# A change to a kernel

A Trainium2 kernel in raw Bass. Each change is traced through the code before it is run; then its result is given, and at the end why.

## The inputs

From the reference program:

~~~python
kernel_name = 'mk_macaron_d1_jaxref_r8_72aaf0'
_drawn_inputs = setup_inputs
def setup_inputs(seed: int=0):
    np.random.seed(seed)
    _w = jnp.asarray
    def _L0_attn_setup():
        import jax, jax.numpy as jnp
        import numpy as np
        N_HEADS = 16
        ROPE_BASE = 10000.0
        def _rope(x):
            B, L, H, Dh = x.shape
            half = Dh // 2
            inv_freq = 1.0 / ROPE_BASE ** (jnp.arange(0, half, dtype=jnp.float32) / half)
            ang = jnp.arange(L, dtype=jnp.float32)[:, None] * inv_freq[None, :]
            cos = jnp.concatenate([jnp.cos(ang), jnp.cos(ang)], axis=-1).astype(x.dtype)
            sin = jnp.concatenate([jnp.sin(ang), jnp.sin(ang)], axis=-1).astype(x.dtype)
            cos = cos[None, :, None, :]
            sin = sin[None, :, None, :]
            x1, x2 = (x[..., :half], x[..., half:])
            rot = jnp.concatenate([-x2, x1], axis=-1)
            return x * cos + rot * sin
        key = jax.random.key(seed)
        k1, k2, k3 = jax.random.split(key, 3)
        B, L, D = (2, 256, 128)
        x = jax.random.normal(k1, (B, L, D), dtype=jnp.float32)
        w_qkv = jax.random.normal(k2, (3 * D, D), dtype=jnp.float32) * D ** (-0.5)
        w_out = jax.random.normal(k3, (D, D), dtype=jnp.float32) * D ** (-0.5)
        return {'x': x, 'w_qkv': w_qkv, 'w_out': w_out}
    _L0_attn_in = _L0_attn_setup()
    def _L0_ffn_setup():
        import jax, jax.numpy as jnp
        import numpy as np
        B, S, D, E, F = (2, 256, 128, 14, 256)
        key = jax.random.key(seed)
        k = jax.random.split(key, 4)
        h = jax.random.normal(k[0], (B, S, D), dtype=jnp.float32)
        router_w = jax.random.normal(k[1], (D, E), dtype=jnp.float32) * 0.02
        w1 = jax.random.uniform(k[2], (E, D, F), dtype=jnp.float32, minval=-1.0, maxval=1.0) * float(np.sqrt(6.0 / D))
        w2 = jax.random.uniform(k[3], (E, F, D), dtype=jnp.float32, minval=-1.0, maxval=1.0) * float(np.sqrt(6.0 / F))
        b1 = jnp.zeros((E, F), dtype=jnp.float32)
        b2 = jnp.zeros((E, D), dtype=jnp.float32)
        return {'h': h, 'router_w': router_w, 'w1': w1, 'b1': b1, 'w2': w2, 'b2': b2}
    _L0_ffn_in = _L0_ffn_setup()
    _d = {'L0_attn_x': _L0_attn_in['x'], 'L0_attn_w_qkv': _L0_attn_in['w_qkv'], 'L0_attn_w_out': _L0_attn_in['w_out'], 'L0_ffn_router_w': _L0_ffn_in['router_w'], 'L0_ffn_w1': _L0_ffn_in['w1'], 'L0_ffn_b1': _L0_ffn_in['b1'], 'L0_ffn_w2': _L0_ffn_in['w2'], 'L0_ffn_b2': _L0_ffn_in['b2']}
    _x0 = _d['L0_attn_x']
    _d['L0_attn_x'] = jax.random.normal(jax.random.fold_in(jax.random.key(seed), 1), (4, 1024, 128), dtype=_x0.dtype)
    del _x0
    return _d
def setup_inputs(seed=0):
    import zlib
    import numpy as np
    out = dict(_drawn_inputs(seed))
    spreads = {'L0_ffn_b1': (0.0, 0.711), 'L0_ffn_b2': (0.0, 0.684)}
    factors = {}
    for name, (base, spread) in spreads.items():
        noise = np.random.default_rng([zlib.crc32(name.encode()), seed]).standard_normal(out[name].shape)
        drawn = base * np.exp(spread * noise) if base else spread * noise
        out[name] = jnp.asarray(drawn.astype(out[name].dtype))
    for name, factor in factors.items():
        out[name] = (out[name] * factor).astype(out[name].dtype)
    return out
~~~

## The kernel

This version passes the check below. Parts that the changes do not touch are left out, as marked.

~~~python
import concourse.bass as bass
from concourse import mybir
from contextlib import ExitStack
FP32 = mybir.dt.float32
BF16 = mybir.dt.bfloat16
ALU = mybir.AluOpType
ACT = mybir.ActivationFunctionType
AX = mybir.AxisListType
P = 128
B, L, D = 4, 1024, 128
H, DH = 16, 8
LT = L // P
HALF = 512
NC = L // HALF
# ... lines 15 to 17 left out
SCALE = float(DH) ** -0.5
STACK = 9 * DH
SHIFT = 96
KROWS = SHIFT + 3
SLOTS = 4
# ... lines 23 to 35 stand in the diff
        self.nc, self.ctx = nc, ctx
    def sb(self, name, shape, dt=FP32):
        return self.ctx.enter_context(self.nc.sbuf_tensor(name, shape, dt))
    def ps(self, name, shape, dt=FP32):
        return self.ctx.enter_context(self.nc.psum_tensor(name, shape, dt))
    def sem(self, name):
        return self.ctx.enter_context(self.nc.semaphore(name))
def over_batches(eng, batch):
    batch(0)
    with eng.Fori(1, B) as b:
        batch(b)
def wait_past(eng, sem, value):
    if not isinstance(value, int) or value > 0:
        eng.wait_ge(sem, value)
def setup_stage(nc, mem, x, w_qkv, w_out, cos, sin, consts):
    m = mem
    s_id = m.sem("identity_made")
    s_ld = m.sem("weights_loaded")
    s_x = m.sem("x_loaded")
    s_tr = m.sem("weights_transposed")
    s_ev = m.sem("weights_copied")
# ... lines 57 to 63 stand in the diff
        def _(sp):
            sp.dma_start(wraw[:, 0:3, :], w_qkv.rearrange("(t p) d -> p t d", p=P)).then_inc(s_ld, 16)
            sp.dma_start(wraw[:, 3, :], w_out).then_inc(s_ld, 16)
            sp.dma_start(m.cos[:, :], cos).then_inc(s_x, 16)
            sp.dma_start(m.sin[:, :], sin).then_inc(s_x, 16)
            sp.dma_start(m.x[:, :, :, :], x.rearrange("b (i p) d -> p b i d", p=P)).then_inc(s_x, 16)
            sp.dma_start(m.consts[:, :], consts).then_inc(s_x, 16)
            sp.wait_ge(s_zero, 1)
            zeros = m.probs[:, 0:1, 0, 0:D].to_broadcast([P, BLOCKS, D])
            sp.dma_start(m.slots_in.rearrange("n p d -> p n d"), zeros).then_inc(s_x, 16)
            sp.wait_ge(s_x, 80)
        @block.gpsimd
        def _(pool):
            pool.memset(m.ident[:, :], 0.0).then_inc(s_id, 1)
            pool.wait_ge(s_id, 1)
            pool.affine_select(out=m.ident[:, :], in_=m.ident[:, :], compare_op=ALU.not_equal, fill=1.0,
                               base=0, pattern=[[-1, P]], channel_multiplier=1).then_inc(s_id, 1)
            pool.wait_ge(s_id, 2)
            pool.tensor_copy(m.ident_bf[:, :], m.ident[:, :]).then_inc(s_id, 1)
# ... lines 83 to 88 left out
            pool.memset(m.ones_bf[:, :], 1.0).then_inc(s_set, 1)
            pool.wait_ge(s_set, 6)
            pool.affine_select(out=m.upper[:, :], in_=m.ones_bf[:, :], compare_op=ALU.is_ge, fill=0.0,
                               base=0, pattern=[[1, P]], channel_multiplier=-1).then_inc(s_set, 1)
# ... lines 93 to 95 left out
        def _(dve):
            dve.memset(m.probs[:, 0, 0, 0:D], 0.0).then_inc(s_zero, 1)
            dve.memset(m.ones[:, :], 1.0)
            dve.memset(m.zeros[:, :], 0.0)
            for s in range(4):
                dve.memset(m.qs[64:96, s, :, :], 0.0)
                dve.memset(m.ks[64:96, s, :, :], 0.0)
                last = dve.memset(m.ks[SHIFT:KROWS, s, :, :], 1.0)
            last.then_inc(s_neg, 1)
            dve.wait_ge(s_ev, 1)
            for half, src, sign in ((0, 1, -1.0), (1, 0, 1.0)):
                for n in range(2):
                    o = m.wrT[:, n, :].rearrange("p (h s d) -> p h s d", s=2, d=DH // 2)[:, :, half, :]
                    i = m.wT[:, n, :].rearrange("p (h s d) -> p h s d", s=2, d=DH // 2)[:, :, src, :]
                    last = dve.tensor_scalar(o, i, sign, None, ALU.mult)
            last.then_inc(s_neg, 1)
            dve.wait_ge(s_neg, 2)
        @block.tensor
        def _(pe):
            pe.wait_ge(s_ld, 32)
            pe.wait_ge(s_id, 2)
            for t in range(4):
                last = pe.transpose(tp[0][:, t * P:(t + 1) * P], wraw[:, t, :], m.ident[:, :])
            last.then_inc(s_tr, 1)
        @block.scalar
        def _(act):
            act.wait_ge(s_tr, 1)
            act.activation(m.wT[:, :, :], tp[0][:, :].rearrange("p (t d) -> p t d", t=4), ACT.Copy).then_inc(s_ev, 1)
            act.wait_ge(s_ev, 1)
def layer_norm_stats(dve, m, stats_done, step):
    for t in range(TILES):
        dve.bn_stats(m.stats[:, t, :], m.x[:, t // LT, t % LT, :]).then_inc(stats_done, 1)
    dve.wait_ge(stats_done, TILES)
    mean0, dev0, mean1, dev1 = (m.stats[:, :, n] for n in (1, 2, 4, 5))
    s, d, v, q = (m.ln_tmp[:, n, :] for n in range(4))
    dve.tensor_tensor(s, mean0, mean1, ALU.add).then_inc(step, 1)
    dve.tensor_tensor(d, mean0, mean1, ALU.subtract).then_inc(step, 1)
    dve.tensor_tensor(v, dev0, dev1, ALU.add).then_inc(step, 1)
    dve.wait_ge(step, 2)
    dve.tensor_tensor(q, d, d, ALU.mult).then_inc(step, 1)
    dve.tensor_scalar(m.mean[:, :], s, 0.5, None, ALU.mult).then_inc(step, 1)
    dve.wait_ge(step, 4)
    dve.scalar_tensor_tensor(out=d, in0=q, scalar=D / 4.0, in1=v, op0=ALU.mult, op1=ALU.add).then_inc(step, 1)
    dve.wait_ge(step, 6)
    dve.tensor_scalar(m.veps[:, :], d, 1.0 / D, EPS, ALU.mult, ALU.add).then_inc(step, 1)
# ... lines 141 to 143 left out
def normalise(dve, m, b, xn, xn_done):
    for i in range(LT):
        t = b * LT + i
        dve.tensor_scalar(xn[:, i, :], m.x[:, b, i, :], m.mean[:, bass.ds(t, 1)], m.rstd[:, bass.ds(t, 1)],
                          ALU.subtract, ALU.mult).then_inc(xn_done, 1)
def ffn_stage(nc, mem, name, w1, b1, w2, b2, router):
    m = mem
    sem = lambda s: m.sem(f"{name}_{s}")
    stats_done, ln_step = sem("stats_done"), sem("ln_step")
# ... lines 153 to 177 stand in the diff
            sp.dma_start(m.router[:, :], router).then_inc(router_loaded, 16)
            sp.dma_start(m.b1_rows[:, :], b1.rearrange("e (c p) -> (e c) p", p=P)).then_inc(bias_loaded, 16)
            sp.dma_start(m.wx[:, :, W1:W1 + F], w1.rearrange("e p f -> p e f")).then_inc(w_loaded, 16)
            for c in range(FC):
# ... lines 182 to 219 stand in the diff
        def _(act):
# ... lines 221 to 385 stand in the diff
                    t = LT * b + i
                    dve.scalar_tensor_tensor(out=m.x[:, b, i, :], in0=m.rows[:, b, i, :], scalar=m.half_p[:, t:t + 1],
                                             in1=m.x[:, b, i, :], op0=ALU.mult, op1=ALU.add).then_inc(combined, 1)
            dve.wait_ge(combined, TILES)
def project_stage(nc, mem):
# ... lines 391 to 394 left out
    xn_done = m.sem("xn_done")
    xn_turned = m.sem("xn_turned")
# ... lines 397 to 410 left out
    with nc.Block() as block:
        @block.vector
        def _(dve):
            layer_norm_stats(dve, m, stats_done, ln_step)
            dve.wait_ge(rstd_done, 1)
            def batch(b):
                wait_past(dve, xn_turned, NC * b)
                normalise(dve, m, b, m.xn, xn_done)
                for c in range(NC):
                    dve.wait_ge(proj_done, b * NC + c + 1)
                    wait_past(dve, roped, (b * NC + c) * 2)
                    cs = slice(c * HALF, (c + 1) * HALF)
                    for n in range(2):
                        dve.tensor_tensor(m.tcos[:, n, :], banks[c][2 * n], m.cos[:, cs], ALU.mult).then_inc(scaled, 1)
                        dve.tensor_tensor(m.tsin[:, n, :], banks[c][2 * n + 1], m.sin[:, cs], ALU.mult).then_inc(scaled, 1)
                    for n in range(2):
                        dve.wait_ge(scaled, (b * NC + c) * 4 + 2 * n + 2)
                        wait_past(dve, lo_done, (b * NC + c) * 2)
                        dve.tensor_tensor(m.roped[:, n, :], m.tcos[:, n, :], m.tsin[:, n, :], ALU.add).then_inc(roped, 1)
                for c in range(NC):
                    dve.wait_ge(v_done, b * NC + c + 1)
                    dve.tensor_copy(m.v[:, b, 4 * c:4 * c + 4, :], banks[0][c].rearrange("p (t d) -> p t d", d=D)).then_inc(v_kept, 1)
            over_batches(dve, batch)
        @block.tensor
        def _(pe):
            def batch(b):
                for c in range(NC):
                    pe.wait_ge(xn_done, b * LT + 4 * c + 4)
                    wait_past(pe, scaled, b * 8)
                    for t in range(4):
                        last = pe.transpose(m.st[c][:, t * P:(t + 1) * P], m.xn[:, 4 * c + t, :], m.ident[:, :])
                    last.then_inc(xn_turned, 1)
                for c in range(NC):
# ... lines 444 to 446 left out
                    for n in range(2):
                        pe.matmul(banks[c][2 * n], m.wT[:, n, :], m.xnT[:, cs], start=True, stop=True)
                        last = pe.matmul(banks[c][2 * n + 1], m.wrT[:, n, :], m.xnT[:, cs], start=True, stop=True)
                    last.then_inc(proj_done, 1)
                pe.wait_ge(scaled, b * 8 + 4)
                for c in range(NC):
                    for t in range(4):
                        i = 4 * c + t
                        last = pe.matmul(banks[0][c][:, t * P:(t + 1) * P], m.xnT[:, i * P:(i + 1) * P], m.wT[:, 2, :],
# ... lines 456 to 459 left out
        def _(act):
            def batch(b):
                for c in range(NC):
                    act.wait_ge(xn_turned, b * NC + c + 1)
                    wait_past(act, v_done, b * NC)
                    act.activation(m.xnT[:, c * HALF:(c + 1) * HALF], m.st[c][:, :], ACT.Copy).then_inc(xnT_done, 1)
                wait_past(act, stored, b * STORES)
                for c in range(NC):
                    cs = slice(c * HALF, (c + 1) * HALF)
                    for n in range(2):
                        k = 2 * c + n + 1
                        act.wait_ge(roped, b * 4 + k)
                        act.activation(m.parts[:, n, 0, cs], m.roped[:, n, :], ACT.Copy).then_inc(hi_done, 1)
                    for n in range(2):
                        k = 2 * c + n + 1
                        act.wait_ge(rest1, b * 4 + k)
                        act.activation(m.parts[:, n, 1, cs], m.rest[:, n, :], ACT.Copy).then_inc(mid_done, 1)
            over_batches(act, batch)
        @block.gpsimd
        def _(pool):
            layer_norm_roots(pool, m, ln_step, rstd_done)
            def batch(b):
                for c in range(NC):
                    cs = slice(c * HALF, (c + 1) * HALF)
                    for n in range(2):
                        k = 2 * c + n + 1
                        pool.wait_ge(hi_done, b * 4 + k)
                        wait_past(pool, lo_done, b * 4 + 2 * c)
                        pool.tensor_tensor(m.rest[:, n, :], m.roped[:, n, :], m.parts[:, n, 0, cs], ALU.subtract).then_inc(rest1, 1)
                    for n in range(2):
                        k = 2 * c + n + 1
                        pool.wait_ge(mid_done, b * 4 + k)
                        pool.tensor_tensor(m.parts[:, n, 2, cs], m.rest[:, n, :], m.parts[:, n, 1, cs], ALU.subtract).then_inc(lo_done, 1)
# ... lines 493 to 495 left out
            def batch(b):
                sp.wait_ge(lo_done, b * 4 + 4)
                sp.wait_ge(mid_done, b * 4 + 4)
                sp.wait_ge(hi_done, b * 4 + 4)
                for part in range(3):
                    for copy in range(3):
                        sp.dma_start(m.q_store(b, part, copy), m.parts[:, 0, part, :]).then_inc(stored, 16)
                    sp.dma_start(m.k_store(b, part), m.parts[:, 1, part, :]).then_inc(stored, 16)
            over_batches(sp, batch)
            sp.wait_ge(stored, B * STORES)
def attention_stage(nc, mem):
# ... lines 507 to 548 left out
        kind, ahead, j = turn
# ... lines 550 to 569 left out
        kind, ahead, j = turn
# ... lines 571 to 678 left out
    with nc.Block() as block:
# ... lines 680 to 711 left out
        def _(pool):
# ... lines 713 to 716 left out
            def split_maxima(b, u):
                g = NG * b + u
                mx = m.maxima[:, u % 2, :]
# ... lines 720 to 753 left out
def output_stage(nc, mem):
    m = mem
    turned = m.sem("attn_turned")
    kept = m.sem("attnT_kept")
    out_done = m.sem("out_projected")
    added = m.sem("x_added")
    with nc.Block() as block:
        @block.tensor
        def _(pe):
            for b in range(B):
                for c in range(NC):
                    wait_past(pe, kept, NC * b)
                    for t in range(4):
                        last = pe.transpose(m.st[c][:, t * P:(t + 1) * P], m.attn[:, b, 4 * c + t, :], m.ident[:, :])
                    last.then_inc(turned, 1)
                for c in range(NC):
                    pe.wait_ge(kept, NC * b + c + 1)
                    wait_past(pe, added, NC * b)
                    for t in range(4):
                        last = pe.matmul(m.av[c][:, t * P:(t + 1) * P], m.xnT[:, (4 * c + t) * P:(4 * c + t + 1) * P],
                                         m.wT[:, 3, :], start=True, stop=True)
                    last.then_inc(out_done, 1)
        @block.scalar
        def _(act):
            for b in range(B):
                for c in range(NC):
                    act.wait_ge(turned, NC * b + c + 1)
                    wait_past(act, out_done, NC * b)
                    act.activation(m.xnT[:, c * HALF:(c + 1) * HALF], m.st[c][:, :], ACT.Copy).then_inc(kept, 1)
        @block.vector
        def _(dve):
            for b in range(B):
                for c in range(NC):
                    dve.wait_ge(out_done, NC * b + c + 1)
                    xs = m.x[:, b, 4 * c:4 * c + 4, :]
                    dve.tensor_tensor(xs, m.av[c][:, :].rearrange("p (t d) -> p t d", d=D), xs, ALU.add).then_inc(added, 1)
            dve.wait_ge(added, NC * B)
def program(nc, x, w_qkv, w_out, router, w1, b1, w2, b2, cos, sin, consts, out):
    with ExitStack() as ctx:
# ... lines 793 to 807 left out
        m.ident = m.sb("identity", [P, P])
        m.ident_bf = m.sb("identity_bf", [P, P], BF16)
        m.wT = m.sb("w_transposed", [P, 4, D])
        m.wrT = m.sb("w_rotated", [P, 2, D])
        m.cos = m.sb("rope_cos", [P, L])
        m.sin = m.sb("rope_sin", [P, L])
        m.stats = m.sb("ln_stats", [P, TILES, 6])
        m.ln_tmp = m.sb("ln_steps", [P, 4, TILES])
        m.mean = m.sb("ln_mean", [P, TILES])
# ... lines 817 to 823 stand in the diff
        m.vgroup = m.sb("v_group", [P, 2, LT, GH, 32])
        m.maxima = m.sb("maxima", [P, 2, GH * LT])
        m.mneg = m.sb("maxima_negated", [P, GH * LT])
        m.zeros = m.sb("zeros", [P, GH * LT])
# ... lines 828 to 834 stand in the diff
        m.av = [m.ps(f"av{i}", [P, HALF]) for i in range(2)]
        shared = m.sb("shared", [P, SHARED])
        at = [0]
        def take(n):
            at[0] += n
            assert at[0] <= SHARED
            return shared[:, at[0] - n:at[0]]
        m.probs = take(2 * GH * L).rearrange("p (s h t) -> p s h t", s=2, h=GH)
        m.v = take(B * LT * D).rearrange("p (b i d) -> p b i d", b=B, i=LT)
        m.parts = take(3 * L).bitcast(BF16).rearrange("p (n i t) -> p n i t", n=2, i=3)
        m.xn = m.probs[:, 0, 0, :].rearrange("p (i d) -> p i d", d=D)
        m.tcos = m.probs[:, 0, 1, :].rearrange("p (n t) -> p n t", n=2)
        m.tsin = m.probs[:, 0, 2, :].rearrange("p (n t) -> p n t", n=2)
        m.roped = m.probs[:, 0, 3, :].rearrange("p (n t) -> p n t", n=2)
# ... lines 849 to 859 stand in the diff
        m.b1_rows = m.sb("b1_rows", [E * FC, P])
        m.rt = [m.sb(f"routing{i}", [P, TILES, E]) for i in range(5)]
        m.choice = m.sb("choice", [P, TILES, E], BF16)
# ... lines 863 to 872 stand in the diff
        m.block_f = m.sb("block_count", [1, BLOCKS])
        m.block_e = m.sb("block_experts", [1, BLOCKS], mybir.dt.int32)
        m.psum_e = m.sb("exp_sums", [P, TILES])
        m.half_p = m.sb("half_probability", [P, TILES])
        m.slots_in = nc.dram_tensor("slots_in", (BLOCKS, P, D), FP32, kind="Internal").ap()
        m.slots_out = nc.dram_tensor("slots_out", (BLOCKS, P, D), FP32, kind="Internal").ap()
        setup_stage(nc, m, x, w_qkv, w_out, cos, sin, consts)
        ffn_stage(nc, m, "ffn1", w1, b1, w2, b2, router)
        project_stage(nc, m)
        attention_stage(nc, m)
        output_stage(nc, m)
        ffn_stage(nc, m, "ffn2", w1, b1, w2, b2, router)
        s_out = m.sem("out_stored")
        with nc.Block() as block:
# ... lines 887 to 890 left out
def rope_tables():
    import numpy as np
    half = DH // 2
    inv = (np.float32(1.0) / np.power(np.float32(10000.0), np.arange(half, dtype=np.float32) / np.float32(half))).astype(np.float32)
    ang = (np.arange(L, dtype=np.float32)[:, None] * inv[None, :]).astype(np.float32)
    cos = np.concatenate([np.cos(ang), np.cos(ang)], axis=-1).astype(np.float32).T
    sin = np.concatenate([np.sin(ang), np.sin(ang)], axis=-1).astype(np.float32).T
# ... lines 898 to 904 stand in the diff
    import numpy as _np
    import concourse.bacc as _bacc
    from concourse import mybir as _mybir
    from concourse.bass_utils import run_bass_kernel_spmd as _run
    nc = _bacc.Bacc("TRN2", target_bir_lowering=False, num_devices=1)
    arrays, args = {}, []
    cos, sin = rope_tables()
    given = [(n, inputs[n]) for n in _INS] + [("rope_cos", cos), ("rope_sin", sin), ("shape_constants", shape_constants())]
    for name, a in given:
        a = _np.ascontiguousarray(a)
        arrays[f"in_{name}_dram"] = a
        args.append(nc.dram_tensor(f"in_{name}_dram", a.shape, _mybir.dt.from_np(a.dtype), kind="ExternalInput").ap())
# ... lines 917 to 920 left out
~~~

## The check

Each version is built for the chip and then run in the instruction-level simulator with its race detector on. The run must end, and the outputs must be finite and agree with the reference within bounds. A version can fail by a data race, a semaphore race, a deadlock, NaN or inf, wrong values, a read of memory that it has not written, or a refusal by the build. The simulator fills memory that was never written with NaN and refuses most reads of bytes that still belong to an earlier tile.

## Change 1, to the kernel above

~~~diff
--- before.py
+++ after.py
@@ -23,13 +23,16 @@
 E, F = 14, 256
 FC = F // P
 TILES = B * LT
-BLOCKS = TILES + E - 1
-RING = 3
+HT = TILES // 2
+RING = 5
+ROUNDS = 2 * -(-(HT + E - 1) // RING)
+BLOCKS = ROUNDS * RING
+HB = BLOCKS // 2
 W1, B1 = 0, F
 W2 = B1 + FC
 B2 = W2 + FC * D
 WX = B2 + D
-assert BLOCKS % RING == 0
+assert ROUNDS % 4 == 0
 SHARED = 2 * GH * L + B * LT * D + 3 * L
 class Memory:
     def __init__(self, nc, ctx):
@@ -57,7 +60,7 @@
     s_neg = m.sem("weights_rotated")
     s_set = m.sem("constants_set")
     s_zero = m.sem("zeros_made")
-    wraw = m.sb("w_raw", [P, 4, D])
+    wraw = m.xnT[:, 0:4 * D].rearrange("p (t d) -> p t d", t=4)
     tp = m.st
     with nc.Block() as block:
         @block.sync
@@ -153,25 +156,36 @@
     rstd_done, xn_done = sem("rstd_done"), sem("xn_done")
     router_loaded, bias_loaded, w_loaded = sem("router_loaded"), sem("bias_loaded"), sem("experts_loaded")
     bias_turned, bias_kept = sem("bias_turned"), sem("bias_kept")
-    turned, kept, copied = sem("xn_turned"), sem("xnT_kept"), sem("xn_copied")
+    turned, kept = sem("xn_turned"), sem("xnT_kept")
     logits_done = sem("logits_done")
     r = sem("routing_step")
     exped, prefixed, placed = sem("router_exp"), sem("prefixed"), sem("slots_placed")
     scattered = sem("rows_scattered")
     gathered = [sem(f"rows_gathered{b}") for b in range(B)]
-    block_loaded = [sem(f"block{i}_loaded") for i in range(RING)]
-    block_stored = [sem(f"block{i}_stored") for i in range(RING)]
+    round_loaded = [sem(f"round{i}_loaded") for i in range(2)]
+    round_stored = [sem(f"round{i}_stored") for i in range(2)]
     block_turned, block_kept = sem("block_turned"), sem("block_kept")
     w_copied = sem("block_weights_copied")
     hidden_done, gelu_done = sem("hidden_done"), sem("gelu_done")
     y_done, y_kept = sem("y_done"), sem("y_kept")
     combined = sem("combined")
     xs, ys = m.slots_in, m.slots_out
+    CHUNKS = TILES // 4
+    CHOICE, SHIFTED, ROUTING = 5, 6, 23
+    UP, DOWN = 2, 4
     logits = m.av[0][:, 0:TILES * E].rearrange("p (t e) -> p t e", e=E)
-    prefix = m.mx[0][:, 0:TILES * E].rearrange("p (t e) -> p t e", e=E)
-    totals = m.mx[0][:, HALF:HALF + TILES * E].rearrange("p (t e) -> p e t", e=E)
-    own = [m.st[0][:, :], m.st[1][:, :], m.mx[0][:, 0:HALF]]
-    yb = [m.av[0][:, 0:D], m.av[1][:, 0:D], m.mx[1][:, 0:D]]
+    own = [m.st[0][:, :], m.st[1][:, :], m.mx[0][:, 0:HALF], m.mx[0][:, HALF:], m.mx[1][:, 0:HALF]]
+    yb = [m.av[0][:, 0:D], m.av[1][:, 0:D], m.mx[1][:, HALF:HALF + D]]
+    yb = [yb[i % 3] for i in range(RING)]
+    assert len(own) == RING
+    def blocks(eng, step):
+        for k in range(2 * RING):
+            step(k, k)
+        with eng.Fori(1, BLOCKS // (2 * RING)) as it:
+            for i in range(2 * RING):
+                step(it * 2 * RING + i, i)
+    def late(k, n):
+        return not isinstance(k, int) or k >= n
     with nc.Block() as block:
         @block.sync
         def _(sp):
@@ -182,38 +196,35 @@
                 sp.dma_start(m.wx[:, :, W2 + c * D:W2 + (c + 1) * D],
                              w2[:, c * P:(c + 1) * P, :].rearrange("e p d -> p e d")).then_inc(w_loaded, 16)
             sp.dma_start(m.wx[:, :, B2:B2 + D], b2.unsqueeze(0).to_broadcast([P, E, D])).then_inc(w_loaded, 16)
-            sp.wait_ge(scattered, 16 * TILES)
-            def load(j, i):
-                sp.dma_start(m.xblk[:, i, :], xs[j, :, :]).then_inc(block_loaded[i], 16)
-            def store(j, i):
-                sp.wait_ge(y_kept, j + 1)
-                sp.dma_start(ys[j, :, :], m.yblk[:, i, :]).then_inc(block_stored[i], 16)
-            for i in range(RING):
-                load(i, i)
-            with sp.Fori(0, BLOCKS // RING - 1) as it:
-                for i in range(RING):
-                    sp.wait_ge(block_turned, it * RING + i + 1)
-                    load(it * RING + RING + i, i)
-                    store(it * RING + i, i)
-            for i in range(RING):
-                store(BLOCKS - RING + i, i)
-            for i in range(RING):
-                sp.wait_ge(block_stored[i], 16 * (BLOCKS // RING))
+            def load(n):
+                sp.dma_start(m.xblk[:, n % 2, :, :], xs[n * RING:(n + 1) * RING, :, :].rearrange("n p d -> p n d"))\
+                    .then_inc(round_loaded[n % 2], 16)
+            sp.wait_ge(scattered, 16 * HT)
+            load(0)
+            load(1)
+            for n in range(ROUNDS):
+                if n + 2 < ROUNDS:
+                    if n + 2 == ROUNDS // 2:
+                        sp.wait_ge(scattered, 16 * TILES)
+                    sp.wait_ge(block_turned, RING * (n + 1))
+                    load(n + 2)
+                sp.wait_ge(y_kept, RING * (n + 1))
+                sp.dma_start(ys[n * RING:(n + 1) * RING, :, :].rearrange("n p d -> p n d"), m.yblk[:, n % 2, :, :])\
+                    .then_inc(round_stored[n % 2], 16)
+            for i in range(2):
+                sp.wait_ge(round_stored[i], 16 * ROUNDS // 2)
         @block.gpsimd
         def _(pool):
             layer_norm_roots(pool, m, ln_step, rstd_done)
-            def batch(b):
-                pool.wait_ge(xn_done, b * LT + LT)
-                pool.tensor_copy(m.rows[:, b, :, :], m.fxn[:, :, :]).then_inc(copied, 1)
-            over_batches(pool, batch)
-            pool.wait_ge(placed, 1)
-            pool.wait_ge(copied, B)
             for t in range(TILES):
+                if t % HT == 0:
+                    pool.wait_ge(placed, t // HT + 1)
                 pool.indirect_dma_start(xs.rearrange("n p d -> (n p) d"), bass.IndirectOffsetOnAxis(m.slot_i[:, t:t + 1], 0),
                                         m.rows[:, t // LT, t % LT, :], None).then_inc(scattered, 16)
-            for i in range(RING):
-                pool.wait_ge(block_stored[i], 16 * (BLOCKS // RING))
             for t in range(TILES):
+                if t % HT == 0:
+                    for i in range(2):
+                        pool.wait_ge(round_stored[i], 16 * (ROUNDS // 4) * (t // HT + 1))
                 pool.indirect_dma_start(m.rows[:, t // LT, t % LT, :], None, ys.rearrange("n p d -> (n p) d"),
                                         bass.IndirectOffsetOnAxis(m.slot_i[:, t:t + 1], 0)).then_inc(gathered[t // LT], 16)
         @block.scalar
@@ -221,165 +232,187 @@
             act.wait_ge(bias_turned, 1)
             act.activation(m.wx[:, :, B1:B1 + FC], m.av[1][:, 0:E * FC].rearrange("p (e c) -> p e c", c=FC),
                            ACT.Copy).then_inc(bias_kept, 1)
-            def batch(b):
-                for c in range(NC):
-                    act.wait_ge(turned, NC * b + c + 1)
-                    wait_past(act, logits_done, NC * b)
-                    act.activation(m.xnT[:, c * HALF:(c + 1) * HALF], m.st[c][:, :], ACT.Copy).then_inc(kept, 1)
-            over_batches(act, batch)
-            act.wait_ge(r, 6)
-            act.activation(m.rt[3][:, :, :], m.rt[2][:, :, :], ACT.Exp).then_inc(exped, 1)
-            def gelu(j, i):
-                act.wait_ge(hidden_done, j + 1)
+            for h in range(2):
+                for c in range(h * CHUNKS // 2, (h + 1) * CHUNKS // 2):
+                    act.wait_ge(turned, c + 1)
+                    wait_past(act, logits_done, c - 3)
+                    act.activation(m.fxnT[:, c % 4, :], m.st[c % 2][:, :], ACT.Copy).then_inc(kept, 1)
+                act.wait_ge(r, h * ROUTING + SHIFTED)
+                ts = slice(h * HT, (h + 1) * HT)
+                act.activation(m.rt[3][:, ts, :], m.rt[2][:, ts, :], ACT.Exp).then_inc(exped, 1)
+            def gelu(k, i):
+                act.wait_ge(hidden_done, k + 1)
+                if late(k, RING):
+                    act.wait_ge(y_done, k - RING + 1)
                 for c in range(FC):
                     last = act.activation(m.hid[:, i, c, :], own[i][:, P * (c + 1):P * (c + 2)], ACT.Gelu,
                                           bias=m.wblk[:, i, B1 + c:B1 + c + 1])
                 last.then_inc(gelu_done, 1)
-            for i in range(RING):
-                gelu(i, i)
-            with act.Fori(1, BLOCKS // RING) as it:
-                for i in range(RING):
-                    gelu(it * RING + i, i)
+            def step(k, n):
+                act.wait_ge(block_turned, k + 1)
+                act.activation(m.xT[:, n % RING, :], own[n % RING][:, 0:P], ACT.Copy).then_inc(block_kept, 1)
+                if late(k, UP):
+                    gelu(k - UP, (n - UP) % RING)
+            blocks(act, step)
+            for k in range(BLOCKS - UP, BLOCKS):
+                gelu(k, k % RING)
         @block.tensor
         def _(pe):
             pe.wait_ge(bias_loaded, 16)
             pe.transpose(m.av[1][:, 0:E * FC], m.b1_rows[:, :], m.ident[0:E * FC, 0:E * FC]).then_inc(bias_turned, 1)
             pe.wait_ge(router_loaded, 16)
-            def batch(b):
-                for c in range(NC):
-                    pe.wait_ge(xn_done, LT * b + 4 * c + 4)
-                    wait_past(pe, kept, NC * b)
+            def chunk_logits(c):
+                pe.wait_ge(kept, c + 1)
+                for t in range(4):
+                    last = pe.matmul(logits[:, 4 * c + t, :], m.fxnT[:, c % 4, t * P:(t + 1) * P], m.router[:, :],
+                                     start=True, stop=True)
+                last.then_inc(logits_done, 1)
+            for h in range(2):
+                chunks = range(h * CHUNKS // 2, (h + 1) * CHUNKS // 2)
+                for c in chunks:
+                    pe.wait_ge(xn_done, 4 * c + 4)
+                    wait_past(pe, kept, c - 1)
                     for t in range(4):
-                        last = pe.transpose(m.st[c][:, t * P:(t + 1) * P], m.fxn[:, 4 * c + t, :], m.ident[:, :])
+                        last = pe.transpose(m.st[c % 2][:, t * P:(t + 1) * P], m.rows[:, c * 4 // LT, (4 * c + t) % LT, :],
+                                            m.ident[:, :])
                     last.then_inc(turned, 1)
-                for c in range(NC):
-                    pe.wait_ge(kept, NC * b + c + 1)
-                    for t in range(4):
-                        i = 4 * c + t
-                        last = pe.matmul(logits[:, b * LT + i, :], m.xnT[:, i * P:(i + 1) * P], m.router[:, :],
-                                         start=True, stop=True)
-                    last.then_inc(logits_done, 1)
-            over_batches(pe, batch)
-            pe.wait_ge(r, 5)
-            choice = m.choice[:, :, :].rearrange("p t e -> p (t e)")
-            pe.matmul(m.mx[0][:, 0:TILES * E], m.upper[:, :], choice, start=True, stop=True)
-            pe.matmul(m.mx[0][:, HALF:HALF + TILES * E], m.ones_bf[:, :], choice, start=True, stop=True).then_inc(prefixed, 1)
-            def step(k, i, turn, up, down):
-                if turn:
-                    pe.wait_ge(block_loaded[i], 16 * m.round[0] + 16)
-                    if not isinstance(k, int) or k >= RING:
-                        pe.wait_ge(gelu_done, k - RING + 1)
-                    pe.transpose(own[i][:, 0:P], m.xblk[:, i, :], m.ident[:, :]).then_inc(block_turned, 1)
-                if up:
-                    q = (i - 1) % RING
-                    pe.wait_ge(block_kept, k)
-                    pe.wait_ge(w_copied, k)
-                    for c in range(FC):
-                        last = pe.matmul(own[q][:, P * (c + 1):P * (c + 2)], m.wblk[:, q, W1 + c * P:W1 + (c + 1) * P],
-                                         m.xT[:, q, :], start=True, stop=True)
-                    last.then_inc(hidden_done, 1)
-                if down:
-                    q = (i - 2) % RING
-                    pe.wait_ge(gelu_done, k - 1)
-                    if not isinstance(k, int) or k > RING:
-                        pe.wait_ge(y_kept, k - RING)
-                    for c in range(FC):
-                        last = pe.matmul(yb[q], m.hid[:, q, c, :], m.wblk[:, q, W2 + c * D:W2 + (c + 1) * D],
-                                         start=(c == 0), stop=(c == FC - 1))
-                    last.then_inc(y_done, 1)
+                    if c > chunks[0]:
+                        chunk_logits(c - 1)
+                chunk_logits(chunks[-1])
+                pe.wait_ge(r, h * ROUTING + CHOICE)
+                choice = m.choice[:, h * HT:(h + 1) * HT, :].rearrange("p t e -> p (t e)")
+                at = h * HT * E
+                pe.matmul(m.mx[0][:, at:at + HT * E], m.upper[:, :], choice, start=True, stop=True)
+                pe.matmul(m.mx[0][:, HALF + at:HALF + at + HT * E], m.ones_bf[:, :], choice,
+                          start=True, stop=True).then_inc(prefixed, 1)
+            def turn(k, i, first, n):
+                if i == 0:
+                    pe.wait_ge(round_loaded[first], 16 * n + 16)
+                if late(k, RING):
+                    pe.wait_ge(gelu_done, k - RING + 1)
+                pe.transpose(own[i][:, 0:P], m.xblk[:, first, i, :], m.ident[:, :]).then_inc(block_turned, 1)
+            def up(k, i):
+                pe.wait_ge(block_kept, k + 1)
+                pe.wait_ge(w_copied, k + 1)
+                for c in range(FC):
+                    last = pe.matmul(own[i][:, P * (c + 1):P * (c + 2)], m.wblk[:, i, W1 + c * P:W1 + (c + 1) * P],
+                                     m.xT[:, i, :], start=True, stop=True)
+                last.then_inc(hidden_done, 1)
+            def down(k, i):
+                pe.wait_ge(gelu_done, k + 1)
+                if late(k, 2):
+                    pe.wait_ge(y_kept, k - 1)
+                for c in range(FC):
+                    last = pe.matmul(yb[i], m.hid[:, i, c, :], m.wblk[:, i, W2 + c * D:W2 + (c + 1) * D],
+                                     start=(c == 0), stop=(c == FC - 1))
+                last.then_inc(y_done, 1)
+            def step(k, n):
+                turn(k, n % RING, n // RING, k // (2 * RING) if isinstance(k, int) else m.pair[0])
+                if late(k, UP):
+                    up(k - UP, (n - UP) % RING)
+                if late(k, DOWN):
+                    down(k - DOWN, (n - DOWN) % RING)
             for k in range(2 * RING):
-                m.round = [k // RING]
-                step(k, k % RING, True, k >= 1, k >= 2)
-            with pe.Fori(2, BLOCKS // RING) as it:
-                m.round = [it]
-                for i in range(RING):
-                    step(it * RING + i, i, True, True, True)
-            step(BLOCKS, 0, False, True, True)
-            step(BLOCKS + 1, 1, False, False, True)
+                step(k, k)
+            with pe.Fori(1, BLOCKS // (2 * RING)) as it:
+                m.pair = [it]
+                for i in range(2 * RING):
+                    step(it * 2 * RING + i, i)
+            for k in range(BLOCKS, BLOCKS + DOWN):
+                if k < BLOCKS + UP:
+                    up(k - UP, (k - UP) % RING)
+                down(k - DOWN, (k - DOWN) % RING)
         @block.vector
         def _(dve):
             layer_norm_stats(dve, m, stats_done, ln_step)
             dve.wait_ge(rstd_done, 1)
-            def batch(b):
-                wait_past(dve, copied, b)
-                wait_past(dve, turned, NC * b)
-                normalise(dve, m, b, m.fxn, xn_done)
-            over_batches(dve, batch)
-            dve.wait_ge(logits_done, NC * B)
-            T = m.rt
             count = [0]
-            def step(make, *args, **kw):
+            def routing(make, *args, **kw):
                 if count[0]:
                     dve.wait_ge(r, count[0])
                 make(*args, **kw).then_inc(r, 1)
                 count[0] += 1
             def over_e(a):
-                return a.unsqueeze(2).to_broadcast([P, TILES, E])
+                return a.unsqueeze(2).to_broadcast([P, HT, E])
             def over_t(a):
-                return a.unsqueeze(1).to_broadcast([P, TILES, E])
+                return a.unsqueeze(1).to_broadcast([P, HT, E])
             flip = lambda a: a.rearrange("p t e -> p (t e)").rearrange("p (e t) -> p e t", e=E)
-            step(dve.tensor_reduce, m.tmax[:, :], logits, AX.X, ALU.max)
-            step(dve.tensor_tensor, T[0][:, :, :], logits, over_e(m.tmax[:, :]), ALU.is_equal)
-            step(dve.tensor_tensor, T[1][:, :, :], T[0][:, :, :], over_t(m.consts[:, 0:E]), ALU.mult)
-            step(dve.tensor_reduce, m.tfirst[:, :], T[1][:, :, :], AX.X, ALU.max)
-            step(dve.tensor_tensor, m.choice[:, :, :], over_t(m.consts[:, 0:E]), over_e(m.tfirst[:, :]), ALU.is_equal)
-            step(dve.tensor_tensor, T[2][:, :, :], logits, over_e(m.tmax[:, :]), ALU.subtract)
-            dve.wait_ge(prefixed, 1)
-            tot, cum, base = flip(T[0][:, :, :]), flip(T[1][:, :, :]), flip(T[4][:, :, :])
-            step(dve.tensor_copy, tot, totals)
-            step(dve.tensor_tensor_scan, cum.rearrange("p e t -> p (e t)"), m.ones[:, 0:TILES * E],
-                 tot.rearrange("p e t -> p (e t)"), 0.0, ALU.mult, ALU.add)
-            cnt, nb, bend, t1, t2 = (m.per_e[:, n, :] for n in range(5))
-            step(dve.tensor_reduce, cnt, tot, AX.X, ALU.add)
-            step(dve.tensor_tensor, base, cnt.unsqueeze(2).to_broadcast([P, E, TILES]),
-                 m.consts[:, E:E + TILES].unsqueeze(1).to_broadcast([P, E, TILES]), ALU.is_gt)
-            step(dve.tensor_reduce, nb, base, AX.X, ALU.add)
-            step(dve.tensor_tensor_scan, bend, m.ones[:, 0:E], nb, 0.0, ALU.mult, ALU.add)
-            step(dve.tensor_tensor, t1, bend, nb, ALU.subtract)
-            step(dve.scalar_tensor_tensor, out=t2, in0=cum[:, :, TILES - 1], scalar=1.0, in1=cnt, op0=ALU.add, op1=ALU.subtract)
-            step(dve.scalar_tensor_tensor, out=t1, in0=t1, scalar=float(P), in1=t2, op0=ALU.mult, op1=ALU.subtract)
-            step(dve.tensor_tensor, cum, cum, tot, ALU.subtract)
-            step(dve.tensor_tensor, base, cum, t1.unsqueeze(2).to_broadcast([P, E, TILES]), ALU.add)
-            step(dve.tensor_tensor, T[0][:, :, :], prefix, base.rearrange("p e t -> p t e"), ALU.add)
-            step(dve.tensor_tensor, T[1][:, :, :], T[0][:, :, :], m.choice[:, :, :], ALU.mult)
-            step(dve.tensor_reduce, m.slot_f[:, :], T[1][:, :, :], AX.X, ALU.add)
-            dve.wait_ge(r, count[0])
-            dve.tensor_copy(m.slot_i[:, :], m.slot_f[:, :]).then_inc(placed, 1)
-            last_block = m.block_cmp[:, :, :]
-            step(dve.tensor_tensor, last_block, bend[0:1, :].unsqueeze(1).to_broadcast([1, BLOCKS, E]),
-                 m.consts[0:1, E + TILES:E + TILES + BLOCKS].unsqueeze(2).to_broadcast([1, BLOCKS, E]), ALU.is_le)
-            step(dve.tensor_reduce, m.block_f[:, :], last_block, AX.X, ALU.add)
-            step(dve.tensor_scalar, m.block_e[:, :], m.block_f[:, :], float(E - 1), None, ALU.min)
-            dve.wait_ge(exped, 1)
-            step(dve.tensor_reduce, m.psum_e[:, :], T[3][:, :, :], AX.X, ALU.add)
-            step(dve.reciprocal, m.tmax[:, :], m.psum_e[:, :])
-            step(dve.tensor_scalar, m.half_p[:, :], m.tmax[:, :], 0.5, None, ALU.mult)
-            dve.wait_ge(r, count[0])
+            def route(h):
+                ts, bs = slice(h * HT, (h + 1) * HT), slice(h * HB, (h + 1) * HB)
+                T = [a[:, ts, :] for a in m.rt]
+                lg, choice = logits[:, ts, :], m.choice[:, ts, :]
+                tmax, tfirst = m.tmax[:, ts], m.tfirst[:, ts]
+                at = h * HT * E
+                prefix = m.mx[0][:, at:at + HT * E].rearrange("p (t e) -> p t e", e=E)
+                totals = m.mx[0][:, HALF + at:HALF + at + HT * E].rearrange("p (t e) -> p e t", e=E)
+                routing(dve.tensor_reduce, tmax, lg, AX.X, ALU.max)
+                routing(dve.tensor_tensor, T[0], lg, over_e(tmax), ALU.is_equal)
+                routing(dve.tensor_tensor, T[1], T[0], over_t(m.consts[:, 0:E]), ALU.mult)
+                routing(dve.tensor_reduce, tfirst, T[1], AX.X, ALU.max)
+                routing(dve.tensor_tensor, choice, over_t(m.consts[:, 0:E]), over_e(tfirst), ALU.is_equal)
+                assert count[0] == h * ROUTING + CHOICE
+                routing(dve.tensor_tensor, T[2], lg, over_e(tmax), ALU.subtract)
+                assert count[0] == h * ROUTING + SHIFTED
+                dve.wait_ge(prefixed, h + 1)
+                tot, cum, base = flip(T[0]), flip(T[1]), flip(T[4])
+                routing(dve.tensor_copy, tot, totals)
+                routing(dve.tensor_tensor_scan, cum.rearrange("p e t -> p (e t)"), m.ones[:, 0:HT * E],
+                     tot.rearrange("p e t -> p (e t)"), 0.0, ALU.mult, ALU.add)
+                cnt, nb, bend, t1, t2 = (m.per_e[:, h, n, :] for n in range(5))
+                routing(dve.tensor_reduce, cnt, tot, AX.X, ALU.add)
+                routing(dve.tensor_tensor, base, cnt.unsqueeze(2).to_broadcast([P, E, HT]),
+                     m.consts[:, E:E + HT].unsqueeze(1).to_broadcast([P, E, HT]), ALU.is_gt)
+                routing(dve.tensor_reduce, nb, base, AX.X, ALU.add)
+                routing(dve.tensor_tensor_scan, bend, m.ones[:, 0:E], nb, 0.0, ALU.mult, ALU.add)
+                routing(dve.tensor_tensor, t1, bend, nb, ALU.subtract)
+                routing(dve.scalar_tensor_tensor, out=t2, in0=cum[:, :, HT - 1], scalar=1.0 - h * HB * P, in1=cnt,
+                     op0=ALU.add, op1=ALU.subtract)
+                routing(dve.scalar_tensor_tensor, out=t1, in0=t1, scalar=float(P), in1=t2, op0=ALU.mult, op1=ALU.subtract)
+                routing(dve.tensor_tensor, cum, cum, tot, ALU.subtract)
+                routing(dve.tensor_tensor, base, cum, t1.unsqueeze(2).to_broadcast([P, E, HT]), ALU.add)
+                routing(dve.tensor_tensor, T[0], prefix, base.rearrange("p e t -> p t e"), ALU.add)
+                routing(dve.tensor_tensor, T[1], T[0], choice, ALU.mult)
+                routing(dve.tensor_reduce, m.slot_f[:, ts], T[1], AX.X, ALU.add)
+                dve.wait_ge(r, count[0])
+                dve.tensor_copy(m.slot_i[:, ts], m.slot_f[:, ts]).then_inc(placed, 1)
+                routing(dve.tensor_tensor, m.block_cmp[:, bs, :], bend[0:1, :].unsqueeze(1).to_broadcast([1, HB, E]),
+                     m.consts[0:1, E + HT:E + HT + HB].unsqueeze(2).to_broadcast([1, HB, E]), ALU.is_le)
+                routing(dve.tensor_reduce, m.block_f[:, bs], m.block_cmp[:, bs, :], AX.X, ALU.add)
+                routing(dve.tensor_scalar, m.block_e[:, bs], m.block_f[:, bs], float(E - 1), None, ALU.min)
+                assert count[0] == (h + 1) * ROUTING
+            for h in range(2):
+                for b in range(h * B // 2, (h + 1) * B // 2):
+                    normalise(dve, m, b, m.rows[:, b, :, :], xn_done)
+                dve.wait_ge(logits_done, (h + 1) * CHUNKS // 2)
+                route(h)
             dve.wait_ge(w_loaded, 16 * (2 + FC))
             dve.wait_ge(bias_kept, 1)
-            def turn(k, i):
-                dve.wait_ge(block_turned, k + 1)
-                dve.tensor_copy(m.xT[:, i, :], own[i][:, 0:P]).then_inc(block_kept, 1)
-                if not isinstance(k, int) or k >= RING:
+            dve.wait_ge(r, count[0])
+            def keep(k, n, full):
+                dve.wait_ge(y_done, k + 1)
+                if full is not None:
+                    dve.wait_ge(round_stored[n // RING], full)
+                i = n % RING
+                dve.tensor_tensor(m.yblk[:, n // RING, i, :], yb[i], m.wblk[:, i, B2:B2 + D], ALU.add).then_inc(y_kept, 1)
+            def step(k, n, full):
+                if late(k, RING):
                     dve.wait_ge(y_kept, k - RING + 1)
                 e = dve.value_load(m.block_e[0:1, bass.ds(k, 1)], min_val=0, max_val=E - 1)
-                dve.tensor_copy(m.wblk[:, i, :], m.wx[:, e, :]).then_inc(w_copied, 1)
-            def keep(j, i, full):
-                dve.wait_ge(y_done, j + 1)
-                if full is not None:
-                    dve.wait_ge(block_stored[i], full)
-                dve.tensor_tensor(m.yblk[:, i, :], yb[i], m.wblk[:, i, B2:B2 + D], ALU.add).then_inc(y_kept, 1)
+                dve.tensor_copy(m.wblk[:, n % RING, :], m.wx[:, e, :]).then_inc(w_copied, 1)
+                if late(k, DOWN):
+                    keep(k - DOWN, (n - DOWN) % (2 * RING), full if (n - DOWN) % RING == 0 else None)
             for k in range(2 * RING):
-                turn(k, k % RING)
-                if k >= 2:
-                    keep(k - 2, (k - 2) % RING, 16 if k - 2 >= RING else None)
-            with dve.Fori(2, BLOCKS // RING) as it:
-                for i in range(RING):
-                    turn(it * RING + i, i)
-                    q = (i - 2) % RING
-                    keep(it * RING + i - 2, q, (it - 1) * 16 if q > i else it * 16)
-            keep(BLOCKS - 2, 1, 16 * (BLOCKS // RING - 1))
-            keep(BLOCKS - 1, 2, 16 * (BLOCKS // RING - 1))
+                step(k, k, None)
+            with dve.Fori(1, BLOCKS // (2 * RING)) as it:
+                for n in range(2 * RING):
+                    step(it * 2 * RING + n, n, it * 16)
+            for n in range(2 * RING - DOWN, 2 * RING):
+                keep(BLOCKS - 2 * RING + n, n, None)
+            dve.wait_ge(exped, 2)
+            routing(dve.tensor_reduce, m.psum_e[:, :], m.rt[3][:, :, :], AX.X, ALU.add)
+            routing(dve.reciprocal, m.tmax[:, :], m.psum_e[:, :])
+            routing(dve.tensor_scalar, m.half_p[:, :], m.tmax[:, :], 0.5, None, ALU.mult)
+            dve.wait_ge(r, count[0])
             for b in range(B):
                 dve.wait_ge(gathered[b], 16 * LT)
                 for i in range(LT):
@@ -817,7 +850,11 @@
         m.veps = m.sb("ln_var_eps", [P, TILES])
         m.rstd = m.sb("ln_rstd", [P, TILES])
         m.minus_half = m.sb("minus_half", [P, TILES])
-        m.xnT = m.sb("xn_transposed", [P, L])
+        scratch = m.sb("scratch", [P, 4 * RING * D])
+        m.xnT = scratch[:, 0:L]
+        m.avs = scratch[:, L:2 * L].rearrange("p (c t) -> p c t", c=NC)
+        m.xblk, m.yblk = (scratch[:, n * 2 * RING * D:(n + 1) * 2 * RING * D].rearrange("p (s r d) -> p s r d", s=2, d=D)
+                          for n in range(2))
         m.attn = m.sb("attn_tokens", [P, B, LT, D])
         m.qs = m.sb("q_stacks", [KROWS, SLOTS, GH, L], BF16)
         m.ks = m.sb("k_stacks", [KROWS, SLOTS, GH, L], BF16)
@@ -828,7 +865,6 @@
         m.mrest = m.sb("maxima_rest", [P, GH * LT])
         m.m3 = m.sb("maxima_parts", [P, 3 * GH * LT], BF16)
         m.m3T = m.sb("maxima_rows", [P, 3 * GH * LT], BF16)
-        m.avs = m.sb("av_sums", [P, NC, HALF])
         m.recip = m.sb("sum_recips", [P, LT, GH])
         m.st = [m.ps(f"scores{i}", [P, HALF]) for i in range(2)]
         m.mx = [m.ps(f"turn{i}", [P, L]) for i in range(2)]
@@ -849,11 +885,9 @@
         m.rest = m.probs[:, 1, 0, :].rearrange("p (n t) -> p n t", n=2)
         at[0] = 0
         m.wx = take(E * WX).rearrange("p (e w) -> p e w", e=E)
-        m.fxn = take(LT * D).rearrange("p (i d) -> p i d", d=D)
         m.hid = take(RING * F).rearrange("p (r c t) -> p r c t", r=RING, c=FC)
+        m.fxnT = shared[:, at[0]:at[0] + 4 * HALF].rearrange("p (c t) -> p c t", c=4)
         m.wblk = take(RING * WX).rearrange("p (r w) -> p r w", r=RING)
-        m.xblk = take(RING * D).rearrange("p (r d) -> p r d", r=RING)
-        m.yblk = take(RING * D).rearrange("p (r d) -> p r d", r=RING)
         m.xT = take(RING * P).rearrange("p (r d) -> p r d", r=RING)
         m.rows = m.attn
         m.router = m.sb("router", [P, E])
@@ -863,10 +897,10 @@
         m.ones = m.sb("ones", [P, TILES * E])
         m.ones_bf = m.sb("ones_bf", [P, P], BF16)
         m.upper = m.sb("upper_triangle", [P, P], BF16)
-        m.consts = m.sb("consts", [P, E + TILES + BLOCKS])
+        m.consts = m.sb("consts", [P, E + HT + HB])
         m.tmax = m.sb("logit_max", [P, TILES])
         m.tfirst = m.sb("first_choice", [P, TILES])
-        m.per_e = m.sb("per_expert", [P, 5, E])
+        m.per_e = m.sb("per_expert", [P, 2, 5, E])
         m.slot_f = m.sb("slots", [P, TILES])
         m.slot_i = m.sb("slot_indices", [P, TILES], mybir.dt.uint32)
         m.block_cmp = m.sb("block_compare", [1, BLOCKS, E])
@@ -898,7 +932,7 @@
     return np.tile(cos, (H, 1)), np.tile(sin, (H, 1))
 def shape_constants():
     import numpy as np
-    row = np.concatenate([np.arange(E, 0, -1), np.arange(TILES) * P, np.arange(BLOCKS)]).astype(np.float32)
+    row = np.concatenate([np.arange(E, 0, -1), np.arange(HT) * P, np.arange(HB)]).astype(np.float32)
     return np.tile(row, (P, 1))
 _INS = ["L0_attn_x", "L0_attn_w_qkv", "L0_attn_w_out", "L0_ffn_router_w", "L0_ffn_w1", "L0_ffn_b1", "L0_ffn_w2", "L0_ffn_b2"]
 def kernel(**inputs):
~~~

### Trace

1. The diff in order.
 - Constants: HT=16, RING=5, ROUNDS=2·ceil(29/5)=12, BLOCKS=60, HB=30.
 - Setup: `wraw` becomes a view of `m.xnT`.
 - FFN semaphores: `copied` goes, and `round_loaded`/`round_stored` come in pairs. `scattered` stays one semaphore.
 - PSUM: `own` grows to five banks; `yb` cycles over three.
 - SP: whole-round loads and stores, with a mid-way wait on `scattered`.
 - Pool: the copy of `fxn` goes; scatter and gather run in halves.
 - ACT: `fxnT` ring, exp in halves, and the `xT` copy.
 - PE: chunked router, UP=2, DOWN=4.
 - DVE: `route(h)` twice, and softmax sums at the end.
 - Memory: `scratch` holds `xnT`, `avs`, `xblk`, `yblk`; `fxnT` lies over `wblk`; `consts` and `per_e` are resized.

2. Space. `scratch` has 4·5·128=2560 columns. `xnT` and `avs` take 0:2048; `xblk` takes 0:1280 and `yblk` 1280:2560. The shared area holds wx 14·642=8988, hid to 10268, wblk to 13478, xT to 14118. GH's line is left out, but `m.probs[:, 0, 3, :]` needs GH of at least 4, so SHARED is at least 15360. `take` fits. `fxnT` spans 10268:12316, inside `wblk`.

3. Does `wblk` overwrite `fxnT` early? DVE's first `wblk` copy follows `dve.wait_ge(logits_done, (h + 1) * CHUNKS // 2)` with value 8, so every read of `fxnT` is over. `wraw` is used only in setup's own block.

4. Routing arithmetic. Each half has 2048 tokens: at most 16+13=29 blocks against HB=30. In half 1, t2 = cum+1−3840−cnt, so t1 gains 3840=30·128, the base of block 30. The constants are E, then HT multiples of P, then HB indices; `consts` is 60 wide and `shape_constants` gives 60. The `routing` calls come to 6+14+3=23, agreeing with ROUTING. The numbers are right.

5. Router ring. For chunk 5, PE waits `kept`≥4, so st[1]'s chunk 3 has been copied. ACT waits `logits_done`≥2, so fxnT slot 1 is free. Half-1 logits share bank av[0] with DVE's half-0 reads, but they need `xn_done`≥20, which DVE raises only after it has passed r≥20 in `route(0)`. That pair is ordered.

6. Block pipeline. Turn k=5 waits `gelu_done`≥1; own[0]'s hidden columns are free. gelu(5) waits `y_done`≥1, which frees hid slot 0. down(5) into av0, last used by block 3, waits `y_kept`≥4, so block 3 is kept. In the loop, it=1, n=4 keeps block 10 after `round_stored[0]`≥16; n=9 keeps block 15 after `round_stored[1]`≥16. The tail does up(58), up(59), down(56..59) and keep(56..59). DVE step k needs keep(k−5), done at step k−1; no cycle of waits appears.

7. Round semaphores. load(n+2) is issued after `block_turned`≥5(n+1), which needs round n loaded, so loads of one parity are not in flight together. The fourth store of a parity follows `y_kept` for a round whose first keep waited for 48. Pool's waits for 48 and 96 are therefore unambiguous.

8. Is the same true of `scattered`? Pool issues t=0..15 after `placed`≥1 and, at `if t % HT == 0: pool.wait_ge(placed, t // HT + 1)`, issues t=16..31 after `placed`≥2. All carry `.then_inc(scattered, 16)`. SP runs `sp.wait_ge(scattered, 16 * HT)`, that is 256, before `load(0)`.

9. Does anything hold scatter 16 until scatters 0..15 have landed? `placed`=2 comes from `route(1)` on DVE, which depends on normalise, the transposes, logits and `prefixed`; none waits on `scattered`. Pool itself has no wait on it between the halves. Up to 32 DMAs may thus be in flight on one semaphore. The Trainium skill's DMA page says that DMAs through one engine or queue are not ordered in completion, and that when in-flight DMAs share a semaphore a partial count can be filled by the later one's engine increments. So 255 from the first half plus one from scatter 16 can meet 256 while rows of slot blocks 0..9 are still unwritten. The removed code waited only for the total `16 * TILES`; the later new wait for 512 is also a total and is sound. The 256 wait is a fault.

10. PE's early turns. own[2] is mx[0]'s low bank. PE's steps go turn(0), turn(1), turn(2), and only then up(0) with `pe.wait_ge(w_copied, k + 1)`. Before turn(2) PE has waited for r≥28 and `round_loaded[0]`≥16, the latter depending on half 0 only. `route(1)` on DVE reads `prefix` in columns 224:448 of that low bank at r step 43, after `prefixed`≥2. Is turn(2), writing columns 0:128, ordered after it? No wait covers it. The old order reached a `w_copied` wait in step(1), before turn(2). The bytes are disjoint, but the Trainium skill's PSUM page makes a TensorE write and a VectorE read of one bank and quadrant a collision. turn(3), into the high bank with the totals, is covered by up(0).

11. Is that collision likely in time? Sixteen scatters and a load must come between `placed`=1 and turn(2), while DVE runs 16 normalise steps and some 20 routing steps. Either could come first; the order is missing regardless.

12. Scatter against load. Half-1 scatters write slots from 3840 on, while rounds 0 to 5 cover 0..3839. The actual rows are disjoint, and load(6) waits for 512 at n=4. The first gather needs rounds 4 and 5 stored; both follow that wait. Rows are not overwritten under a scatter.

13. Weighing. Arithmetic, space and progress hold. Two ordering faults stand: the partial wait for 256 on `scattered`, which second-half increments can meet, and turn(2) sharing a bank with `route(1)`'s prefix read. The wait precedes load(0) and hence turn(2), and its ambiguity is there on every schedule, so a semaphore race is the forecast, with the bank conflict as the next candidate. A checker that takes one queue's DMAs as finishing in order would leave only the second.

Verdict before the run: it fails with a semaphore race (chance of passing: 19 in 100).

### Result

The version failed with a data race.

~~~text
PsumBankConflict: PSUM bank conflict (core 0): PE WRITE(turn0) and the earlier DVE READ(turn0) both use PSUM bank 2, partitions 0-31, and nothing orders them: the earlier instruction is DVE instruction #132 and engine PE is only synchronized with DVE instructions through #119.
Prior Instruction I-1079 : DVE TensorTensor wait:S[ffn1_routing_step]>=40 out=[dt.float32@routing0_set+224:[[448, 128], [1, 224]]] in=[dt.float32@turn0_set+224:[[1024, 128], [1, 224]], dt.float32@routing4_set+224:[[448, 128], [1, 16], [16, 14]]] op=AluOpType.add  update:S[ffn1_routing_step]++1
Current Instruction I-680 :  PE Matmult out=[dt.float32@turn0_set:[[1024, 128], [1, 128]]] in=[dt.float32@identity_set:[[128, 128], [1, 128]], dt.float32@scratch_set+256:[[2560, 128], [1, 128]]] start_tensor_calc=True stop_tensor_calc=True is_transpose=True tile_size=(128, 128) tile_position=(0, 0)  update:S[ffn1_block_turned]++1
~~~

## Trying a fix

Step 10 found it: PE's `turn(2)`, I-680, meets DVE instruction #132, I-1079, in PSUM bank 2; its wait for 40 makes it routing step 41, not 43. PE needs a wait before block work. Step 9's `scattered` fault needs one semaphore per half.

~~~diff
--- before.py
+++ after.py
@@ -161,5 +161,5 @@
     r = sem("routing_step")
     exped, prefixed, placed = sem("router_exp"), sem("prefixed"), sem("slots_placed")
-    scattered = sem("rows_scattered")
+    scattered = [sem(f"rows_scattered{h}") for h in range(2)]
     gathered = [sem(f"rows_gathered{b}") for b in range(B)]
     round_loaded = [sem(f"round{i}_loaded") for i in range(2)]
@@ -200,5 +200,5 @@
                 sp.dma_start(m.xblk[:, n % 2, :, :], xs[n * RING:(n + 1) * RING, :, :].rearrange("n p d -> p n d"))\
                     .then_inc(round_loaded[n % 2], 16)
-            sp.wait_ge(scattered, 16 * HT)
+            sp.wait_ge(scattered[0], 16 * HT)
             load(0)
             load(1)
@@ -206,5 +206,5 @@
                 if n + 2 < ROUNDS:
                     if n + 2 == ROUNDS // 2:
-                        sp.wait_ge(scattered, 16 * TILES)
+                        sp.wait_ge(scattered[1], 16 * HT)
                     sp.wait_ge(block_turned, RING * (n + 1))
                     load(n + 2)
@@ -221,5 +221,5 @@
                     pool.wait_ge(placed, t // HT + 1)
                 pool.indirect_dma_start(xs.rearrange("n p d -> (n p) d"), bass.IndirectOffsetOnAxis(m.slot_i[:, t:t + 1], 0),
-                                        m.rows[:, t // LT, t % LT, :], None).then_inc(scattered, 16)
+                                        m.rows[:, t // LT, t % LT, :], None).then_inc(scattered[t // HT], 16)
             for t in range(TILES):
                 if t % HT == 0:
@@ -313,4 +313,5 @@
                 if late(k, DOWN):
                     down(k - DOWN, (n - DOWN) % RING)
+            pe.wait_ge(r, 2 * ROUTING)
             for k in range(2 * RING):
                 step(k, k)
~~~

The wait for 46 puts both `route(1)` reads of `mx[0]` before every block transpose. DVE reaches 46 without block work, so no cycle arises. Each half's 256 is now a total on its own semaphore; the change had freed more semaphores than the one added per stage. The remaining risk is a second race that the first hid, such as half-1 scatters beside half-0 loads if the checker takes whole tensors. A pass is more likely than not. Chance of passing: 76 in 100.

The patched version passed the check.

The run confirms that no reported fault remains (the patched version was not run on a chip). The wait for 46 cures the bank conflict but orders more than the pair needs: a wait for 41 inside `turn(2)` would do. It gives up the overlap of `turn(0)` and `turn(1)` with the rest of `route(1)`. The split of `scattered` was not tested alone, so its hunks are not proven.

## Why change 1 failed

The rule counts bank and partitions, not columns: the PE write and the `prefix` read touch disjoint columns and still need an order. Before the change, `placed` followed the only `prefix` read and preceded every scatter, load and turn; `up` at depth 1 also waited on `w_copied` before `turn(2)`.

A chip can be harmed too (not run): the Trainium skill's PSUM page says that a TensorE write and a VectorE read overlapping in one bank and quadrant raise `PSUM_COLLISION` and mostly return wrong data. Whether they overlap depends on timing.

The trace in hindsight. Step 10 found the very pair; step 13 ranked it second. It said that the `scattered` ambiguity "is there on every schedule". The missing order is: the second half's increments are ordered neither after SP's wait nor after the first half's increments. But a false 256 needs `placed`=2 and a second-half increment before the first half has landed. That was not checked against how far `route(1)` then stood. The message shows PE at `turn(2)`, so `load(0)`, which follows `sp.wait_ge(scattered, 16 * HT)`, had run without a reported objection; a later one is not excluded.

Step 10 also miscounts: with 23 calls in `route(0)`, six before `prefixed` and eleven more up to `base`, the `prefix` read is call 41, not "r step 43". It names `w_copied` as the old protection and misses the stronger one, the chain from `placed` through the scatters and loads.

The shared-semaphore hazard is supported by the Trainium skill's DMA page, but no run reported it. The patched version lacks it: `scattered` becomes one semaphore per half, each waited for in full.

To carry over. When a change lets work start earlier, as block work does here once routing is split into halves, list the accesses that two different engines now make to one PSUM bank in the same quadrant, reads and writes alike. For each pair find the wait that orders it, even where the columns are disjoint.
